# A change to a kernel

A Trainium2 kernel in Tile for eight cores. Each change is traced through the code before it is run; then its result is given, and at the end why.

## The inputs

From the reference program:

~~~python
kernel_name = 'mk_early_fusion_d2_tok_img1024_r4_016a52'
~~~

The reference program's inputs, by name, type and shape, before any split over the cores:

~~~text
x: bfloat16 [32, 3, 96, 96]
txt: bfloat16 [32, 32, 256]
L0_tok_w: bfloat16 [256, 768]
L0_tok_b: bfloat16 [256]
L0_tok_cls_token: bfloat16 [256]
L0_tok_pos: bfloat16 [37, 256]
L0_attn_WQ: bfloat16 [256, 256]
L0_attn_bQ: bfloat16 [256]
L0_attn_WK: bfloat16 [256, 256]
L0_attn_bK: bfloat16 [256]
L0_attn_WV: bfloat16 [256, 256]
L0_attn_bV: bfloat16 [256]
L0_attn_WO: bfloat16 [16, 256]
L0_attn_bO: bfloat16 [256]
L0_ffn_Wr: bfloat16 [256, 8]
L0_ffn_br: bfloat16 [8]
L0_ffn_W1: bfloat16 [8, 256, 512]
L0_ffn_b1: bfloat16 [8, 512]
L0_ffn_W2: bfloat16 [8, 512, 256]
L0_ffn_b2: bfloat16 [8, 256]
L1_attn_c_attn_w: bfloat16 [256, 768]
L1_attn_c_attn_b: bfloat16 [768]
L1_attn_c_proj_w: bfloat16 [256, 256]
L1_attn_c_proj_b: bfloat16 [256]
L1_ffn_w1: bfloat16 [1024, 256]
L1_ffn_conv_w: bfloat16 [1024, 1, 3]
L1_ffn_conv_b: bfloat16 [1024]
L1_ffn_w2: bfloat16 [256, 1024]
~~~

## The kernel

This version passes the check below.

~~~python
from contextlib import ExitStack
import concourse.bass as bass
import concourse.tile as tile
from concourse import mybir
F32 = mybir.dt.float32
BF = mybir.dt.bfloat16
I16 = mybir.dt.int16
ACT = mybir.ActivationFunctionType
ALU = mybir.AluOpType
AX = mybir.AxisListType
ENG = mybir.EngineType
PSUM = bass.MemoryType.PSUM
S = 69
NB = 4
nb = NB
T = nb * S
TT = 92
NT = T // TT
MAGIC = 12582912.0
CORES = ("core_a", "core_b", "hbm")
def input_shard_spec():
    return {"x": (CORES, None, None, None), "txt": (CORES, None, None)}
def kernel(tc, ins, outs):
    with ExitStack() as st:
        cst = st.enter_context(tc.tile_pool(name="cst", bufs=1))
        wk = st.enter_context(tc.tile_pool(name="wk", bufs=2))
        ps = [st.enter_context(tc.tile_pool(name=f"ps{g}", bufs=n, space=PSUM)) for g, n in enumerate((7, 1))]
        _body(tc, tc.nc, ins, outs[0], cst, wk, ps)
def _body(tc, nc, ins, out, cst, wk, pss):
    act, dve, pe, pool, sp = nc.scalar, nc.vector, nc.tensor, nc.gpsimd, nc.sync
    n = [0]
    def ct(shape, dt=BF):
        n[0] += 1
        return cst.tile(shape, dt, name=f"c{n[0]}", tag=f"c{n[0]}")
    cur = [0]
    def mm():
        return pss[cur[0]].tile([128, 512], F32, name="mm", tag="mm")
    def mmb():
        return pss[cur[0]].tile([128, 1024], BF, name="mmb", tag="mm")
    def wt(name, shape, dt=F32, bufs=1):
        return wk.tile(shape, dt, name=name, tag=f"{name}{cur[0]}", bufs=bufs)
    def on(g, fn, *a):
        was, cur[0] = cur[0], g
        r = fn(*a)
        cur[0] = was
        return r
    act.preload_act_table_set("natural_log_exp_and_others")
    X = cst.tile([48, 24, 96], BF, name="X", tag="X")
    x = ins["x"]
    wtok = ct([128, 2, 768])
    txt = ct([128, 256])
    pos = ct([37, 256])
    va_ = ct([12, 128])
    vb_ = ct([48, 128])
    def xload(eng, b, c):
        eng.dma_start(out=X[16 * c:16 * c + 16, 6 * b:6 * b + 6, :],
                      in_=x[b, c, :, :].rearrange("(r y) w -> y r w", y=16))
    def rows(eng, t, r0, k, off, cnt):
        eng.dma_start(out=t[r0:r0 + cnt, :], in_=ins[k][off:off + 128 * cnt].rearrange("(r f) -> r f", f=128))
    def kp(k):
        return ins[k][:, :].rearrange("(t p) f -> p t f", p=128)
    wnat = ct([128, 2, 3, 256])
    sp.dma_start(out=wtok[:], in_=kp("L0_tok_w"))
    for c in range(3):
        xload(sp, 0, c)
        xload(pool, 2, c)
    for c in range(3):
        xload(sp, 1, c)
        xload(pool, 3, c)
    rows(pool, va_, 0, "L0_tok_b", 0, 2)
    rows(pool, va_, 2, "L0_tok_cls_token", 0, 2)
    sp.dma_start(out=pos[:], in_=ins["L0_tok_pos"][:, :])
    sp.dma_start(out=txt[:], in_=ins["txt"][:, :, :].rearrange("b t d -> (b t) d"))
    rows(sp, va_, 4, "L0_attn_bQ", 0, 2)
    rows(sp, va_, 6, "L0_attn_bK", 0, 2)
    for i, k in enumerate(("WQ", "WK", "WV")):
        sp.dma_start(out=wnat[:, :, i, :], in_=kp("L0_attn_" + k))
    rows(sp, va_, 8, "L0_attn_bV", 0, 2)
    rows(sp, va_, 10, "L0_attn_bO", 0, 2)
    wo = ct([128, 256])
    sp.dma_start(out=wo[:], in_=ins["L0_attn_WO"][:, :].unsqueeze(0).to_broadcast([8, 16, 256]))
    wr = ct([128, 2, 8])
    sp.dma_start(out=wr[:], in_=kp("L0_ffn_Wr"))
    br = ct([1, 8])
    sp.dma_start(out=br[:], in_=ins["L0_ffn_br"][:].rearrange("(o f) -> o f", o=1))
    b2 = ct([8, 256])
    sp.dma_start(out=b2[:], in_=ins["L0_ffn_b2"][:, :])
    sp.dma_start(out=vb_[8:40, :], in_=ins["L0_ffn_b1"][:, :].rearrange("e (c f) -> (e c) f", f=128))
    rows(sp, vb_, 0, "L1_attn_c_attn_b", 0, 6)
    rows(sp, vb_, 6, "L1_attn_c_proj_b", 0, 2)
    rows(sp, vb_, 40, "L1_ffn_conv_b", 0, 8)
    w1n = ct([128, 8, 256])
    sp.dma_start(out=w1n[:], in_=kp("L1_ffn_w1"))
    w2n = ct([128, 2, 1024])
    sp.dma_start(out=w2n[:], in_=kp("L1_ffn_w2"))
    cw = ct([128, 8, 3])
    sp.dma_start(out=cw[:], in_=ins["L1_ffn_conv_w"][:, :, :].rearrange("(t p) o f -> p t (o f)", p=128))
    W1 = ct([128, 8, 2, 512])
    W2 = ct([128, 8, 4, 256])
    wnat1 = ct([128, 2, 3, 256])
    wp1 = ct([128, 2, 256])
    for q in range(4):
        e0 = 2 * q
        sp.dma_start(out=W1[:, e0:e0 + 2].rearrange("p e t f -> p (e t) f"),
                     in_=ins["L0_ffn_W1"][e0:e0 + 2, :, :].rearrange("e (t p) f -> p (e t) f", p=128))
        sp.dma_start(out=W2[:, e0:e0 + 2].rearrange("p e t f -> p (e t) f"),
                     in_=ins["L0_ffn_W2"][e0:e0 + 2, :, :].rearrange("e (t p) f -> p (e t) f", p=128))
    sp.dma_start(out=wnat1[:].rearrange("p t a f -> p t (a f)"), in_=kp("L1_attn_c_attn_w"))
    sp.dma_start(out=wp1[:], in_=kp("L1_attn_c_proj_w"))
    idf = ct([128, 128], F32)
    dve.memset(idf[:], 0.0)
    pool.affine_select(out=idf[:], in_=idf[:], compare_op=ALU.not_equal, fill=1.0, base=0,
                       pattern=[[-1, 128]], channel_multiplier=1)
    idb = ct([128, 128])
    dve.tensor_copy(idb[:], idf[:])
    mean_m = ct([128, 128])
    dve.memset(mean_m[:], 1.0 / 256.0)
    onesf = ct([128, 128], F32)
    dve.memset(onesf[:], 1.0)
    monesf = ct([128, 128], F32)
    dve.memset(monesf[:], -1.0)
    oner = ct([1, T])
    dve.memset(oner[:], 1.0)
    zer = ct([1, 512])
    dve.memset(zer[:], 0.0)
    eps = ct([128, 1], F32)
    dve.memset(eps[:], 1e-5)
    VA = {}
    for l in range(2):
        for b in range(NB):
            v = ct([S, 16, 17])
            dve.memset(v[:, :, 16:17], 1.0)
            VA[l, b] = v
    def padw(src, i, eng):
        d = ct([128, 2, 16, 32])
        dve.memset(d[:], 0.0)
        eng.tensor_copy(d[:, :, :, 0:16], src[:, :, i, :].rearrange("p t (h d) -> p t h d", d=16))
        return d
    wT = cst.tile([48, 2, 16, 128], BF, name="wT", tag="wT")
    for dt in range(2):
        v = wtok[:, dt, :].rearrange("p (cy x) -> p x cy", x=16)
        for r in range(2):
            ps = mmb()
            for px in range(8):
                pe.transpose(ps[0:48, px * 128:px * 128 + 128], v[:, 8 * r + px], idb[:])
            (act.copy if r else dve.tensor_copy)(wT[:, dt, 8 * r:8 * r + 8].rearrange("p a f -> p (a f)"), ps[0:48, :])
    vT = ct([128, 12], F32)
    ps = mmb()
    pe.transpose(ps[:, 0:12], va_[:], idb[0:12, 0:12])
    dve.tensor_copy(vT[:], ps[:, 0:12])
    hT = ct([128, 2, nb, S], F32)
    posb = ct([128, 2, 37], F32)
    for dt in range(2):
        ps = mmb()
        pe.transpose(ps[:, 0:37], pos[:, dt * 128:dt * 128 + 128], idb[0:37, 0:37])
        dve.tensor_scalar(posb[:, dt, 1:37], ps[:, 1:37], vT[:, dt:dt + 1], None, ALU.add)
        dve.tensor_scalar(posb[:, dt, 0:1], ps[:, 0:1], vT[:, 2 + dt:3 + dt], None, ALU.add)
        ps = mmb()
        pe.transpose(ps[:, 0:128], txt[:, dt * 128:dt * 128 + 128], idb[:])
        dve.tensor_copy(hT[:, dt, :, 0:1], posb[:, dt, 0:1].unsqueeze(1).to_broadcast([128, nb, 1]))
        act.copy(hT[:, dt, :, 37:69], ps[:, 0:128].rearrange("p (b t) -> p b t", b=4))
    Xv = X[:].rearrange("p r (w s) -> p r w s", s=16)
    for dt in range(2):
        ps = mm()
        for px in range(16):
            pe.matmul(ps[:, 0:36 * nb], lhsT=wT[:, dt, px], rhs=Xv[:, :, :, px], start=px == 0, stop=px == 15)
        dve.tensor_tensor(hT[:, dt, :, 1:37], ps[:, 0:36 * nb].rearrange("p (b n) -> p b n", b=nb),
                          posb[:, dt, 1:37].unsqueeze(1).to_broadcast([128, nb, 36]), ALU.add)
    selp = ct([128, 2, 4, 32])
    dve.memset(selp[:], 0.0)
    dve.tensor_copy(selp[:, :, :, 0:16], idb[:].rearrange("p (s i d) -> p s i d", s=2, i=4))
    def padcols(cols, cnt, d):
        ps = mm()
        for s in range(2):
            pe.matmul(ps[:, s * cnt:s * cnt + cnt], lhsT=selp[:, s].rearrange("p i d -> p (i d)"), rhs=cols,
                      start=True, stop=True)
        return lambda: dve.tensor_copy(d[:], ps[:, 0:2 * cnt].rearrange("p (s k) -> p k s", s=2))
    wpf0 = lambda kt, dt: wo[:, dt * 128:dt * 128 + 128]
    wpf1 = lambda kt, dt: wp1[:, kt, dt * 128:dt * 128 + 128]
    def cvec(wfn, bcols, ocols, oscale, c):
        ps = mm()
        for dt in range(2):
            for kt in range(2):
                pe.matmul(ps[:, dt:dt + 1], lhsT=wfn(kt, dt), rhs=bcols[:, kt:kt + 1], start=kt == 0, stop=kt == 1)
        return lambda: dve.scalar_tensor_tensor(c[:], ocols, oscale, ps[:, 0:2], ALU.mult, ALU.add)
    rsum = ct([S, 2, NB, 16], F32)
    RS = {(l, b): rsum[:, l, b] for l in range(2) for b in range(NB)}
    def warm(k):
        ps = mm()
        for _ in range(k):
            pe.matmul(ps[:], lhsT=idb[:], rhs=wnat[:, 0].rearrange("p a f -> p (a f)")[:, 0:512], start=True, stop=True)
    def layernorm(h, fill):
        hb = wt("hb", [128, 2, T], BF)
        sq = wt("sq", [128, 2, T], BF)
        for kt in range(2):
            act.activation(sq[:, kt], h[:, kt], ACT.Square)
            dve.tensor_copy(hb[:, kt], h[:, kt])
        pm, pq = mm()[:, 0:T], mm()[:, 0:T]
        for src, p in ((hb, pm), (sq, pq)):
            for kt in range(2):
                pe.matmul(p, lhsT=mean_m[:], rhs=src[:, kt], start=kt == 0, stop=kt == 1)
        if fill:
            warm(fill)
        m2 = wt("m2", [128, T])
        act.activation(m2[:], pm, ACT.Square)
        var = wt("var", [128, T])
        dve.scalar_tensor_tensor(var[:], m2[:], -1.0, pq, ALU.mult, ALU.add)
        act.activation(var[:], var[:], ACT.Ln, bias=eps[:])
        rs = wt("rs", [128, T], BF)
        act.activation(rs[:], var[:], ACT.Exp, scale=-0.5)
        xc = wt("xc", [128, 2, T], BF)
        dve.tensor_tensor(xc[:], h, pm.unsqueeze(1).to_broadcast([128, 2, T]), ALU.subtract)
        xn = wt("xn", [128, 2, T], BF)
        dve.tensor_tensor(xn[:], xc[:], rs[:].unsqueeze(1).to_broadcast([128, 2, T]), ALU.mult)
        return xn
    def exp_true_max(E, KT, Q1, i, c0, fill):
        sc = mm()
        p0 = 32 * i
        for j in range(4):
            pe.matmul(sc[0:S, j * S:j * S + S], lhsT=Q1[p0:p0 + 32, j, c0:c0 + S],
                      rhs=KT[p0:p0 + 32, j, c0:c0 + S], start=True, stop=True)
        s = wt("safes", [S, 4, S])
        act.activation(s[:].rearrange("p j k -> p (j k)"), sc[0:S, 0:4 * S], ACT.Copy, scale=0.25)
        pool.affine_select(out=s[:], in_=s[:], compare_op=ALU.is_ge, fill=fill, base=0,
                           pattern=[[0, 4], [-1, S]], channel_multiplier=1)
        m = wt("safem", [S, 4])
        dve.tensor_reduce(m[:], s[:], AX.X, ALU.max)
        dve.tensor_tensor(s[:], s[:], m[:].unsqueeze(2).to_broadcast([S, 4, S]), ALU.subtract)
        eb = wt("safee", [S, 4, S], BF)
        act.activation(eb[:], s[:], ACT.Exp)
        ps = mmb()
        for j in range(4):
            pe.transpose(ps[0:S, j * 128:j * 128 + S], eb[:, j], idb[0:S, 0:S])
        dve.tensor_copy(E[:, i], ps[0:S, 0:512].rearrange("p (j q) -> p j q", j=4)[:, :, 0:S])
    def attention(h, l, wq, wk_, bqk, wv, wpf, cv, safe, bubble=None):
        xn = layernorm(h, 0 if l else 6)
        late = bubble() if bubble else []
        if l:
            hc = wt("hc", [128, 2, T], F32)
            for dt in range(2):
                pool.tensor_tensor(hc[:, dt], h[:, dt], cv[:, dt:dt + 1].to_broadcast([128, T]), ALU.add)
            hk = wt("hk", [TT, NT, 256])
            mv = wt("mv", [TT, NT, 2])
            am = wt("am", [TT, NT])
            rs = wt("frs", [TT, NT])
            xqT = wt("xqT", [128, 2, T], BF)
            hps = []
            for t in range(NT):
                ps = mm()
                for dt in range(2):
                    pe.transpose(ps[0:TT, dt * 128:dt * 128 + 128], hc[:, dt, t * TT:t * TT + TT], idf[:])
                hps.append(ps)
            def put(t):
                act.copy(hk[:, t], hps[t][0:TT, 0:256])
            late = late + [lambda t=t: put(t) for t in range(NT)]
        Q1 = wt("Q1", [128, 4, T], BF)
        KT = wt("KT", [128, 4, T], BF)
        for j in range(4):
            for w, dst, r in ((wq, Q1, 0), (wk_, KT, 2)):
                ps = mm()
                for kt in range(2):
                    pe.matmul(ps[:, 0:T], lhsT=w[:, kt, 4 * j:4 * j + 4].rearrange("p h d -> p (h d)"),
                              rhs=xn[:, kt], start=kt == 0, stop=kt == 1)
                bias = bqk[:, r + j // 2, j % 2:j % 2 + 1]
                if r:
                    act.activation(dst[:, j], ps[:, 0:T], ACT.Identity, bias=bias)
                else:
                    dve.tensor_scalar(dst[:, j], ps[:, 0:T], bias, None, ALU.add)
            if late:
                late.pop(0)()
        while late:
            late.pop(0)()
        zT = wt("zT", [128, 2, T], BF)
        Es, av_, zns = {}, {}, {}
        def scores(b):
            c0 = b * S
            E = Es[b] = wt("E", [S, 4, 4, S], BF, 3)
            for i in range(4):
                if safe:
                    exp_true_max(E, KT, Q1, i, c0, -1e30 if l else -1e5)
                    continue
                sc = mm()
                p0 = 32 * i
                for j in range(4):
                    pe.matmul(sc[0:S, j * S:j * S + S], lhsT=KT[p0:p0 + 32, j, c0:c0 + S],
                              rhs=Q1[p0:p0 + 32, j, c0:c0 + S], start=True, stop=True)
                act.activation(E[:, i].rearrange("p j q -> p (j q)"), sc[0:S, 0:4 * S], ACT.Exp, scale=0.25)
                pool.affine_select(out=E[:, i], in_=E[:, i], compare_op=ALU.is_ge, fill=0.0, base=0,
                                   pattern=[[0, 4], [1, S]], channel_multiplier=-1)
        def values(b):
            ps = mm()
            for kt in range(2):
                pe.matmul(ps[0:S, 0:256], lhsT=xn[:, kt, b * S:b * S + S], rhs=wv(kt), start=kt == 0, stop=kt == 1)
            dve.tensor_copy(VA[l, b][:, :, 0:16], ps[0:S, 0:256].rearrange("p (h d) -> p h d", d=16))
        def weighted(b):
            E, va = Es[b], VA[l, b]
            ps = mm()
            for i in range(4):
                for j in range(4):
                    h16 = 4 * j + i
                    pe.matmul(ps[0:S, h16 * 17:h16 * 17 + 17], lhsT=E[:, i, j, :], rhs=va[:, h16, :],
                              start=True, stop=True)
            av = ps[0:S, 0:272].rearrange("p (h d) -> p h d", d=17)
            r = (wt("safer", [S, 16]) if safe else RS[l, b])[:]
            dve.reciprocal(r, av[:, :, 16])
            zn = zns[b] = wt("zn", [S, 16, 16], BF, 2)
            dve.tensor_tensor(zn[:], av[:, :, 0:16], r.unsqueeze(2).to_broadcast([S, 16, 16]), ALU.mult)
        def turn(b):
            ps = mmb()
            for kt in range(2):
                pe.transpose(ps[:, kt * 128:kt * 128 + S],
                             zns[b][:, 8 * kt:8 * kt + 8].rearrange("p h d -> p (h d)"), idb[0:S, 0:S])
            act.copy(zT[:, :, b * S:b * S + S], ps[:, 0:256].rearrange("p (k q) -> p k q", k=2)[:, :, 0:S])
        am1, ai, sc, qi, xq = (wt(k, sh, dt) for k, sh, dt in (
            ("am1", [TT, NT], F32), ("ai", [TT, NT], F32), ("asc", [TT, NT], F32), ("fqi", [TT, NT, 256], I16),
            ("xq", [TT, NT, 256], BF))) if l else [None] * 5
        fxs = {}
        def stats(t):
            ps = mm()
            for kt in range(2):
                pe.matmul(ps[0:TT, 0:256], lhsT=zT[:, kt, t * TT:t * TT + TT], rhs=wp1[:, kt],
                          start=kt == 0, stop=kt == 1)
            dve.tensor_tensor(hk[:, t], ps[0:TT, 0:256], hk[:, t], ALU.add)
            st6 = wt("st6", [TT, 6], F32, 2)
            dve.bn_stats(st6[:], hk[:, t])
            dve.bn_aggr(mv[:, t], st6[:])
        def centre(t):
            fx = fxs[t] = wt("fx", [TT, 256], F32, 2)
            act.activation(fx[:], hk[:, t], ACT.Identity, scale=-1.0, bias=mv[:, t, 0:1])
            act.activation(rs[:, t:t + 1], mv[:, t, 1:2], ACT.Ln, bias=eps[0:TT])
            act.activation(rs[:, t:t + 1], rs[:, t:t + 1], ACT.Exp, scale=-0.5)
        def quant(t):
            w = slice(t, t + 1)
            dve.tensor_reduce(am[:, w], fxs[t][:], AX.X, ALU.max, apply_absolute_value=True)
            dve.tensor_scalar(am1[:, w], am[:, w], rs[:, w], 1e-5, ALU.mult, ALU.max)
            dve.reciprocal(ai[:, w], am1[:, w])
            dve.tensor_scalar(ai[:, w], ai[:, w], rs[:, w], 127.0, ALU.mult, ALU.mult)
            dve.tensor_scalar(sc[:, w], am1[:, w], mns[0:TT, 0:1], 1.0 / 127.0, ALU.mult, ALU.mult)
            dve.tensor_scalar(qi[:, t], hk[:, t], mv[:, t, 0:1], ai[:, w], ALU.subtract, ALU.mult)
            dve.tensor_scalar(xq[:, t], qi[:, t], sc[:, w], None, ALU.mult)
        def quant_turn(t):
            ps = mmb()
            for kt in range(2):
                pe.transpose(ps[:, kt * 128:kt * 128 + TT], xq[:, t, kt * 128:kt * 128 + 128], idb[0:TT, 0:TT])
            act.copy(xqT[:, :, t * TT:t * TT + TT],
                     ps[:, 0:256].rearrange("p (k q) -> p k q", k=2)[:, :, 0:TT])
        for it in range(nb + 2):
            if it < nb:
                scores(it)
                values(it)
            if 0 < it <= nb:
                weighted(it - 1)
            if 1 < it <= nb + 1:
                turn(it - 2)
            if l:
                if it == 4:
                    stats(0)
                if it == 5:
                    centre(0)
                    stats(1)
                    stats(2)
                    centre(1)
                    centre(2)
                    dummy = wt("dummy", [1, 1])
                    act.activation(dummy[:], eps[0:1], ACT.Silu)
                    warm(4)
                    for t in range(NT):
                        quant(t)
                        quant_turn(t)
                        if t < NT - 1:
                            warm(2)
        if l:
            return hk, xqT
        hn = wt("hn", [128, 2, T], F32, 2)
        for dt in range(2):
            ps = mm()
            for kt in range(2):
                pe.matmul(ps[:, 0:T], lhsT=wpf(kt, dt), rhs=zT[:, kt], start=kt == 0, stop=kt == 1)
            dve.scalar_tensor_tensor(hn[:, dt], ps[:, 0:T], cv[:, dt:dt + 1], h[:, dt], ALU.add, ALU.add)
        return hn[:]
    def moe(h, extra):
        xn = layernorm(h, 6)
        ps = mm()
        lg = ps[0:TT, 0:NT * 8].rearrange("p (b e) -> p b e", e=8)
        for t in range(NT):
            pe.matmul(lg[:, t], lhsT=oner[0:1, 0:TT], rhs=br[0:1, :], start=True, stop=False)
            for kt in range(2):
                pe.matmul(lg[:, t], lhsT=xn[:, kt, t * TT:t * TT + TT], rhs=wr[:, kt], start=False, stop=kt == 1)
        hid = {}
        def hidden(e, c):
            ps = mm()
            for kt in range(2):
                pe.matmul(ps[:, 0:T], lhsT=W1[:, e, kt, c * 128:c * 128 + 128], rhs=xn[:, kt],
                          start=kt == 0, stop=kt == 1)
            hr = wt("hr", [128, T], BF, 10)
            o = 8 + 4 * e + c
            act.activation(hr[:], ps[:, 0:T], ACT.Relu, bias=vB[:, o:o + 1])
            hid[e, c] = hr[:]
        mx = wt("mx", [TT, NT])
        dve.tensor_reduce(mx[:], lg, AX.X, ALU.max)
        d = wt("d", [TT, NT, 8])
        dve.tensor_tensor(d[:], lg, mx[:].unsqueeze(2).to_broadcast([TT, NT, 8]), ALU.subtract)
        ex = wt("ex", [TT, NT, 8])
        act.activation(ex[:], d[:], ACT.Exp)
        w = wt("w", [TT, NT, 8])
        dve.scalar_tensor_tensor(w[:], d[:], 0.0, prio[:], ALU.is_ge, ALU.mult)
        wm = wt("wm", [TT, NT])
        dve.tensor_reduce(wm[:], w[:], AX.X, ALU.max)
        oh = wt("oh", [TT, NT, 8])
        dve.tensor_tensor(oh[:], w[:], wm[:].unsqueeze(2).to_broadcast([TT, NT, 8]), ALU.is_equal)
        se = wt("se", [TT, NT])
        dve.tensor_reduce(se[:], ex[:], AX.X, ALU.add)
        pm = wt("pm", [TT, NT])
        dve.reciprocal(pm[:], se[:])
        gt = wt("gt", [TT, NT, 8], BF)
        dve.tensor_tensor(gt[:], oh[:], pm[:].unsqueeze(2).to_broadcast([TT, NT, 8]), ALU.mult)
        for c in range(4):
            hidden(0, c)
        ps = mmb()
        for t in range(NT):
            pe.transpose(ps[0:8, t * 128:t * 128 + TT], gt[:, t], idb[0:TT, 0:TT])
        gT = wt("gT", [8, NT, TT], BF)
        act.copy(gT[:], ps[0:8, 0:NT * 128].rearrange("p (b q) -> p b q", b=NT)[:, :, 0:TT])
        gTf = gT[:].rearrange("p b q -> p (b q)")
        gb = wt("gb", [128, 8, T], BF)
        def gate(e):
            ps = mm()
            pe.matmul(ps[:, 0:T], lhsT=sel[:, e], rhs=gTf, start=True, stop=True)
            act.copy(gb[:, e], ps[:, 0:T])
        gate(0)
        gate(1)
        y = [mm()[:, 0:T] for _ in range(2)]
        then = []
        for e in range(8):
            if e < 6:
                gate(e + 2)
            for c in range(4):
                hg = wt("hg", [128, T], BF, 6)
                if e < 7:
                    hidden(e + 1, c)
                dve.tensor_tensor(hg[:], hid[e, c], gb[:, e], ALU.mult)
                for dt in range(2):
                    pe.matmul(y[dt], lhsT=W2[:, e, c, dt * 128:dt * 128 + 128], rhs=hg[:],
                              start=e + c == 0, stop=e == 7 and c == 3)
            if e == 6:
                for dt in range(2):
                    pe.matmul(y[dt], lhsT=b2[:, dt * 128:dt * 128 + 128], rhs=gTf, start=False, stop=False)
            for f in then:
                f()
            then = [g for g in [on(1, f) for f in extra.get(e, ())] if g]
        for f in then:
            f()
        hn = wt("hn", [128, 2, T], F32, 2)
        for dt in range(2):
            dve.tensor_tensor(hn[:, dt], y[dt], h[:, dt], ALU.add)
        return hn[:]
    q = cst.tile([128, 2, 2048], BF, name="q", tag="wT")
    wabs = ct([128, 2, 2], F32)
    mns = ct([128, 2], F32)
    th = ct([128, 2, 2], F32)
    w1T = ct([128, 8, 2, 128])
    w2T = ct([128, 8, 2, 128])
    flat = [w[:].rearrange("p a f -> p (a f)") for w in (w1n, w2n)]
    qv = [q[:, 0].rearrange("p (m k d) -> p m k d", m=8, k=2), q[:, 1].rearrange("p (t m d) -> p m t d", t=2, m=8)]
    def wq_abs(i, half):
        dve.tensor_scalar(q[:, i], flat[i], 0.0, 0.0, ALU.min if half else ALU.max, ALU.add,
                          accum_out=wabs[:, i, half:half + 1])
    def wq_mean(i):
        ps = mm()
        for half, m in enumerate((onesf, monesf)):
            pe.matmul(ps[:, 0:1], lhsT=m[:], rhs=wabs[:, i, half:half + 1], start=half == 0, stop=half == 1)
        def thresholds():
            dve.tensor_scalar(mns[:, i:i + 1], ps[:, 0:1], 1.0 / 262144.0, 1e-5, ALU.mult, ALU.max)
            dve.tensor_scalar(th[:, i, 0:1], mns[:, i:i + 1], 0.5, None, ALU.mult)
            dve.tensor_scalar(th[:, i, 1:2], mns[:, i:i + 1], -0.5, None, ALU.mult)
            dve.tensor_scalar(q[:, i], flat[i], th[:, i, 0:1], None, ALU.is_gt)
        return thresholds
    def wq_sign(i):
        junk = cst.tile([128, 2304], BF, name="junk", tag="X")[:, 0:2048]
        dve.tensor_scalar(junk, flat[i], th[:, i, 1:2], None, ALU.is_lt)
        pool.tensor_tensor(q[:, i], q[:, i], junk, ALU.subtract)
    def wq_turn(i, r):
        ps = mmb()
        for k in range(8):
            m, kt = divmod(r * 8 + k, 2)
            pe.transpose(ps[:, k * 128:k * 128 + 128], qv[i][:, m, kt], idb[:])
        dst = (w1T, w2T)[i][:, 4 * r:4 * r + 4].rearrange("p m k d -> p (m k d)")
        return lambda: dve.tensor_copy(dst, ps[:])
    def conv_diag():
        for m in range(8):
            pool.tensor_tensor(dg[:, 3 * m:3 * m + 3], idb[:].unsqueeze(1).to_broadcast([128, 3, 128]),
                               cw[:, m].unsqueeze(2).to_broadcast([128, 3, 128]), ALU.mult)
    mine = ct([TT, NT, 256])
    def ffn2(hk, xqT, send, aside):
        u = wt("u", [128, 8, T], BF)
        pb = wt("pb", [128, 4, T], BF)
        zps = {}
        def up(m):
            ps = mm()
            for kt in range(2):
                pe.matmul(ps[:, 0:T], lhsT=w1T[:, m, kt], rhs=xqT[:, kt], start=kt == 0, stop=kt == 1)
            zp = zps[m] = wt("zp", [128, nb, S + 2], BF, 4)
            pool.memset(zp[:, :, 0:S + 2:S + 1], 0.0)
            (act.copy if m % 2 else dve.tensor_copy)(zp[:, :, 1:S + 1], ps[:, 0:T].rearrange("p (b q) -> p b q", b=nb))
        def conv(m):
            ps = mm()
            for j in range(3):
                pe.matmul(ps[:, 0:T], lhsT=dg[:, 3 * m + j], rhs=zps[m][:, :, j:j + S], start=j == 0, stop=j == 2)
            act.activation(u[:, m], ps[:, 0:T], ACT.Silu, bias=vB[:, 40 + m:41 + m])
            if m % 2:
                dve.tensor_reduce(pb[:, m // 2], u[:, m - 1:m + 1].rearrange("p m t -> p t m"), AX.X, ALU.max,
                                  apply_absolute_value=True)
                if m > 1:
                    dve.tensor_tensor(pb[:, m // 2], pb[:, m // 2 - 1], pb[:, m // 2], ALU.max)
        for m in range(10):
            if m < 8:
                up(m)
            if m > 1:
                conv(m - 2)
            if aside and m > 2:
                on(1, aside.pop(0))
        ps = mmb()
        for t in range(NT):
            pe.transpose(ps[0:TT, t * 128:t * 128 + 128], pb[:, 3, t * TT:t * TT + TT], idb[:])
        warm(4)
        am = wt("bm", [TT, NT])
        dve.tensor_reduce(am[:], ps[0:TT, 0:NT * 128].rearrange("p (b q) -> p b q", b=NT), AX.X, ALU.max)
        am1 = wt("bm1", [TT, NT])
        dve.tensor_scalar(am1[:], am[:], 1e-5, 1.0 / 127.0, ALU.max, ALU.mult)
        ai = wt("bi", [TT, NT])
        dve.reciprocal(ai[:], am1[:])
        di = wt("di", [TT, NT, TT])
        dve.tensor_tensor(di[:], idf[0:TT, 0:TT].unsqueeze(1).to_broadcast([TT, NT, TT]),
                          ai[:].unsqueeze(2).to_broadcast([TT, NT, TT]), ALU.mult)
        bc = mm()
        pe.matmul(bc[:, 0:T], lhsT=onesf[0:TT, :], rhs=di[:].rearrange("p b q -> p (b q)"), start=True, stop=True)
        warm(4)
        sc = wt("bsc", [TT, NT])
        qi = wt("qi", [128, 8, T], I16)
        hq = wt("hq", [128, 8, T], BF)
        o = []
        for t in range(NT):
            w = slice(t * TT, t * TT + TT)
            dve.tensor_tensor(qi[:, :, w], u[:, :, w], bc[:, w].unsqueeze(1).to_broadcast([128, 8, TT]), ALU.mult)
            (act.copy if t == 1 else dve.tensor_copy)(hq[:, :, w], qi[:, :, w])
            if t == 0:
                dve.tensor_scalar(sc[:], am1[:], mns[0:TT, 1:2], None, ALU.mult)
            ps = mm()
            for m in range(8):
                pe.matmul(ps[0:TT, 0:256], lhsT=hq[:, m, w], rhs=w2T[:, m].rearrange("p k d -> p (k d)"),
                          start=m == 0, stop=m == 7)
            o.append(ps)
        for t in range(NT):
            dve.scalar_tensor_tensor(mine[:, t], o[t][0:TT, 0:256], sc[:, t:t + 1], hk[:, t], ALU.mult, ALU.add)
            send(t)
    def run(safe):
        h = attention(hT[:].rearrange("p t b q -> p t (b q)"), 0, wq0, wk0, bqk0, lambda kt: wnat[:, kt, 2, :],
                      wpf0, cv0, safe)
        if not safe:
            on(1, late_consts)
        h = moe(h, {} if safe else {
            0: [lambda: wq_abs(0, 0), conv_diag], 1: [lambda: wq_abs(0, 1)],
            2: [lambda: wq_mean(0), lambda: wq_abs(1, 0)], 3: [lambda: wq_abs(1, 1), lambda: pad_weights(0)],
            4: [lambda: wq_sign(0), lambda: wq_mean(1)], 5: [lambda: pad_weights(1), layer1_bias],
            6: [lambda: wq_sign(1), lambda: wq_turn(0, 0)], 7: [lambda: wq_turn(0, 1)]})
        with tc.collective(replica_groups=[list(range(8))], shared_outs=[every[:], cnts[:]], sems=NT + 1) as cc:
            hk, xqT = attention(h, 1, wq1, wk1, bqk1, lambda kt: wnat1[:, kt, 2, :], wpf1, cv1, safe,
                                None if safe else lambda: [wq_turn(1, 0), wq_turn(1, 1)])
            def send(t):
                cc.remote_dma_broadcast_einops(every[:, t], mine[:, t], remote_sem=cc.sems[t],
                                               repeat="R p f -> S p R f")
                cc.wait_inc(cc.sems[t], 16, acquire=[every[:, t]])
                for eng, p0, p1 in ((sp, 0, 80), (act, 80, TT)):
                    eng.dma_start(out=o[p0:p1, :, t], in_=every[p0:p1, t])
            def count():
                okt = wt("okt", [S, 128])
                rv = rsum[:].rearrange("p l b h -> p (l b h)")
                dve.tensor_scalar(okt[:], rv, 1e-20, None, ALU.is_ge)
                dve.scalar_tensor_tensor(okt[:], rv, 1e20, okt[:], ALU.is_le, ALU.mult)
                dve.tensor_reduce(cnt[:], okt[:], AX.X, ALU.add)
                cc.remote_dma_broadcast_einops(cnts[:], cnt[:], remote_sem=cc.sems[NT], repeat="R p f -> S p R f")
                cc.wait_inc(cc.sems[NT], 16, acquire=[cnts[:]])
            def total():
                ps = mm()
                pe.matmul(ps[0:1, 0:8], lhsT=onesf[0:S, 0:1], rhs=cnts[:, :, 0], start=True, stop=True)
                tot = wt("tot", [1, 1])
                dve.tensor_reduce(tot[:], ps[0:1, 0:8], AX.X, ALU.add)
                dve.tensor_copy(cnti[:], tot[:])
            none = lambda: None
            ffn2(hk, xqT, send, [] if safe else [count, none, none, none, none, none, total])
    cnt = ct([S, 1], F32)
    cnts = ct([S, 8, 1], F32)
    every = ct([TT, NT, 8, 256])
    o = out[:, :, :].rearrange("n s d -> (n s) d").rearrange("(r t p) d -> p r t d", t=NT, p=TT)
    cur[0] = 0
    bqk0 = ct([128, 4, 2], F32)
    vTb = ct([128, 12])
    dve.tensor_copy(vTb[:], vT[:])
    padcols(vTb[:, 4:8], 4, bqk0)()
    wq0, wk0 = padw(wnat, 0, dve), padw(wnat, 1, dve)
    cv0 = ct([128, 2], F32)
    cvec(wpf0, vTb[:, 8:10], vT[:, 10:12], 16.0, cv0)()
    cur[0] = 0
    vB = ct([128, 48], F32)
    vBb = ct([128, 8])
    sel = ct([8, 8, 128])
    prio = ct([TT, NT, 8], F32)
    dg = ct([128, 24, 128])
    dve.memset(sel[:], 0.0)
    pool.affine_select(out=sel[:], in_=sel[:], compare_op=ALU.not_equal, fill=1.0, base=0,
                       pattern=[[-1, 8], [0, 128]], channel_multiplier=1)
    pool.iota(prio[:], pattern=[[0, NT], [-1, 8]], base=8, channel_multiplier=0,
              allow_small_or_imprecise_dtypes=True)
    l1 = [ct([128, 2, 16, 32]) for _ in range(2)]
    for t in l1:
        dve.memset(t[:], 0.0)
    wq1, wk1 = l1
    bqk1 = ct([128, 4, 2], F32)
    cv1 = ct([128, 2], F32)
    cnti = ct([1, 1], mybir.dt.int32)
    def late_consts():
        ps = mmb()
        pe.transpose(ps[:, 0:48], vb_[:], idb[0:48, 0:48])
        dve.tensor_copy(vB[:], ps[:, 0:48])
        dve.tensor_copy(vBb[:], vB[:, 0:8])
    def pad_weights(i):
        dve.tensor_copy(l1[i][:, :, :, 0:16], wnat1[:, :, i, :].rearrange("p t (h d) -> p t h d", d=16))
    def layer1_bias():
        a, b = padcols(vBb[:, 0:4], 4, bqk1), cvec(wpf1, vBb[:, 4:6], vB[:, 6:8], 1.0, cv1)
        def both():
            a()
            b()
        return both
    with tc.manual_schedule(engines={ENG.PE, ENG.Activation, ENG.DVE, ENG.Pool}):
        run(False)
    good = nc.values_load(cnti[0:1, 0:1], min_val=0, max_val=8 * S * 128)
    with tc.If(good < 8 * S * 128):
        with tc.manual_schedule(engines={ENG.PE, ENG.Activation, ENG.DVE, ENG.Pool}):
            run(True)
~~~

## The check

Each version is built for the chip and then run in the instruction-level simulator with its race detector on. The run must end, and the outputs must be finite and agree with the reference within bounds. A version can fail by a data race, a semaphore race, a deadlock, NaN or inf, wrong values, a read of memory that it has not written, or a refusal by the build. The simulator fills memory that was never written with NaN and refuses most reads of bytes that still belong to an earlier tile. Tile gives a tile its slot at its first write; tiles of one tag take their slots in the order in which the code first writes them, while other ready work may be reordered; a deadlock over slots is found when the kernel is built.

## Change 1, to the kernel above

~~~diff
--- before.py
+++ after.py
@@ -44,7 +44,14 @@
         r = fn(*a)
         cur[0] = was
         return r
-    act.preload_act_table_set("natural_log_exp_and_others")
+    order = tc.manual_schedule(engines={ENG.PE, ENG.Activation, ENG.DVE, ENG.Pool})
+    order.__enter__()
+    idf = ct([128, 128], F32)
+    dve.memset(idf[:], 0.0)
+    pool.affine_select(out=idf[:], in_=idf[:], compare_op=ALU.not_equal, fill=1.0, base=0,
+                       pattern=[[-1, 128]], channel_multiplier=1)
+    idb = ct([128, 128])
+    dve.tensor_copy(idb[:], idf[:])
     X = cst.tile([48, 24, 96], BF, name="X", tag="X")
     x = ins["x"]
     wtok = ct([128, 2, 768])
@@ -60,23 +67,22 @@
     def kp(k):
         return ins[k][:, :].rearrange("(t p) f -> p t f", p=128)
     wnat = ct([128, 2, 3, 256])
-    sp.dma_start(out=wtok[:], in_=kp("L0_tok_w"))
-    for c in range(3):
-        xload(sp, 0, c)
-        xload(pool, 2, c)
-    for c in range(3):
-        xload(sp, 1, c)
-        xload(pool, 3, c)
+    for dt in range(2):
+        (act if dt else sp).dma_start(out=wtok[:, dt], in_=ins["L0_tok_w"][dt * 128:dt * 128 + 128, :])
+    for b in range(NB):
+        for c in range(3):
+            xload((sp, sp, act, pool)[b], b, c)
+    act.preload_act_table_set("natural_log_exp_and_others")
+    sp.dma_start(out=pos[:], in_=ins["L0_tok_pos"][:, :])
     rows(pool, va_, 0, "L0_tok_b", 0, 2)
     rows(pool, va_, 2, "L0_tok_cls_token", 0, 2)
-    sp.dma_start(out=pos[:], in_=ins["L0_tok_pos"][:, :])
+    rows(pool, va_, 4, "L0_attn_bQ", 0, 2)
+    rows(pool, va_, 6, "L0_attn_bK", 0, 2)
+    rows(pool, va_, 8, "L0_attn_bV", 0, 2)
+    rows(pool, va_, 10, "L0_attn_bO", 0, 2)
     sp.dma_start(out=txt[:], in_=ins["txt"][:, :, :].rearrange("b t d -> (b t) d"))
-    rows(sp, va_, 4, "L0_attn_bQ", 0, 2)
-    rows(sp, va_, 6, "L0_attn_bK", 0, 2)
     for i, k in enumerate(("WQ", "WK", "WV")):
         sp.dma_start(out=wnat[:, :, i, :], in_=kp("L0_attn_" + k))
-    rows(sp, va_, 8, "L0_attn_bV", 0, 2)
-    rows(sp, va_, 10, "L0_attn_bO", 0, 2)
     wo = ct([128, 256])
     sp.dma_start(out=wo[:], in_=ins["L0_attn_WO"][:, :].unsqueeze(0).to_broadcast([8, 16, 256]))
     wr = ct([128, 2, 8])
@@ -107,12 +113,6 @@
                      in_=ins["L0_ffn_W2"][e0:e0 + 2, :, :].rearrange("e (t p) f -> p (e t) f", p=128))
     sp.dma_start(out=wnat1[:].rearrange("p t a f -> p t (a f)"), in_=kp("L1_attn_c_attn_w"))
     sp.dma_start(out=wp1[:], in_=kp("L1_attn_c_proj_w"))
-    idf = ct([128, 128], F32)
-    dve.memset(idf[:], 0.0)
-    pool.affine_select(out=idf[:], in_=idf[:], compare_op=ALU.not_equal, fill=1.0, base=0,
-                       pattern=[[-1, 128]], channel_multiplier=1)
-    idb = ct([128, 128])
-    dve.tensor_copy(idb[:], idf[:])
     mean_m = ct([128, 128])
     dve.memset(mean_m[:], 1.0 / 256.0)
     onesf = ct([128, 128], F32)
@@ -121,8 +121,6 @@
     dve.memset(monesf[:], -1.0)
     oner = ct([1, T])
     dve.memset(oner[:], 1.0)
-    zer = ct([1, 512])
-    dve.memset(zer[:], 0.0)
     eps = ct([128, 1], F32)
     dve.memset(eps[:], 1e-5)
     VA = {}
@@ -131,11 +129,12 @@
             v = ct([S, 16, 17])
             dve.memset(v[:, :, 16:17], 1.0)
             VA[l, b] = v
+    padq = [ct([128, 2, 16, 32]) for _ in range(2)]
+    for t in padq:
+        pool.memset(t[:], 0.0)
     def padw(src, i, eng):
-        d = ct([128, 2, 16, 32])
-        dve.memset(d[:], 0.0)
-        eng.tensor_copy(d[:, :, :, 0:16], src[:, :, i, :].rearrange("p t (h d) -> p t h d", d=16))
-        return d
+        eng.tensor_copy(padq[i][:, :, :, 0:16], src[:, :, i, :].rearrange("p t (h d) -> p t h d", d=16))
+        return padq[i]
     wT = cst.tile([48, 2, 16, 128], BF, name="wT", tag="wT")
     for dt in range(2):
         v = wtok[:, dt, :].rearrange("p (cy x) -> p x cy", x=16)
@@ -203,13 +202,12 @@
             warm(fill)
         m2 = wt("m2", [128, T])
         act.activation(m2[:], pm, ACT.Square)
+        xc = wt("xc", [128, 2, T], BF)
+        dve.tensor_tensor(xc[:], h, pm.unsqueeze(1).to_broadcast([128, 2, T]), ALU.subtract)
         var = wt("var", [128, T])
         dve.scalar_tensor_tensor(var[:], m2[:], -1.0, pq, ALU.mult, ALU.add)
-        act.activation(var[:], var[:], ACT.Ln, bias=eps[:])
         rs = wt("rs", [128, T], BF)
-        act.activation(rs[:], var[:], ACT.Exp, scale=-0.5)
-        xc = wt("xc", [128, 2, T], BF)
-        dve.tensor_tensor(xc[:], h, pm.unsqueeze(1).to_broadcast([128, 2, T]), ALU.subtract)
+        pool.tensor_scalar(rs[:], var[:], 1e-5, -0.5, ALU.add, ALU.pow)
         xn = wt("xn", [128, 2, T], BF)
         dve.tensor_tensor(xn[:], xc[:], rs[:].unsqueeze(1).to_broadcast([128, 2, T]), ALU.mult)
         return xn
@@ -327,8 +325,7 @@
         def centre(t):
             fx = fxs[t] = wt("fx", [TT, 256], F32, 2)
             act.activation(fx[:], hk[:, t], ACT.Identity, scale=-1.0, bias=mv[:, t, 0:1])
-            act.activation(rs[:, t:t + 1], mv[:, t, 1:2], ACT.Ln, bias=eps[0:TT])
-            act.activation(rs[:, t:t + 1], rs[:, t:t + 1], ACT.Exp, scale=-0.5)
+            pool.tensor_scalar(rs[:, t:t + 1], mv[:, t, 1:2], 1e-5, -0.5, ALU.add, ALU.pow)
         def quant(t):
             w = slice(t, t + 1)
             dve.tensor_reduce(am[:, w], fxs[t][:], AX.X, ALU.max, apply_absolute_value=True)
@@ -606,14 +603,14 @@
     sel = ct([8, 8, 128])
     prio = ct([TT, NT, 8], F32)
     dg = ct([128, 24, 128])
-    dve.memset(sel[:], 0.0)
+    pool.memset(sel[:], 0.0)
     pool.affine_select(out=sel[:], in_=sel[:], compare_op=ALU.not_equal, fill=1.0, base=0,
                        pattern=[[-1, 8], [0, 128]], channel_multiplier=1)
     pool.iota(prio[:], pattern=[[0, NT], [-1, 8]], base=8, channel_multiplier=0,
               allow_small_or_imprecise_dtypes=True)
     l1 = [ct([128, 2, 16, 32]) for _ in range(2)]
     for t in l1:
-        dve.memset(t[:], 0.0)
+        pool.memset(t[:], 0.0)
     wq1, wk1 = l1
     bqk1 = ct([128, 4, 2], F32)
     cv1 = ct([128, 2], F32)
@@ -631,8 +628,8 @@
             a()
             b()
         return both
-    with tc.manual_schedule(engines={ENG.PE, ENG.Activation, ENG.DVE, ENG.Pool}):
-        run(False)
+    run(False)
+    order.__exit__(None, None, None)
     good = nc.values_load(cnti[0:1, 0:1], min_val=0, max_val=8 * S * 128)
     with tc.If(good < 8 * S * 128):
         with tc.manual_schedule(engines={ENG.PE, ENG.Activation, ENG.DVE, ENG.Pool}):
~~~

### Trace

1. Hunks in order.
 - The top hunk opens `order = tc.manual_schedule(...)` by hand for PE, Activation, DVE and Pool. It moves `idf`/`idb` to the front.
 - Loads: `wtok` is split over `sp` and `act`. The X loads go to sp, sp, act, pool by `b`. The table preload now follows them. `pos` comes earlier, and all six `va_` row pairs go to `pool`.
 - The old `idf`/`idb` block and `zer` are deleted.
 - `padq`: two [128,2,16,32] BF tiles are zeroed on Pool, and `padw` fills them.
 - `layernorm`: `xc` is hoisted, and Ln/Exp is replaced by a Pool `tensor_scalar` (add, pow).
 - `centre`: the same replacement into `rs[:, t:t + 1]`.
 - The `sel` and `l1` memsets move to Pool.
 - `run(False)` sits under the outer schedule, and `order.__exit__` follows it.

2. `wtok` split. The old view "(t p) f -> p t f" puts row t*128+p at [p,t]. The new load puts `ins["L0_tok_w"][dt * 128:dt * 128 + 128, :]`, shape [128,768], into `wtok[:, dt]`. For dt=0 these are rows 0..127, for dt=1 rows 128..255. All 256 rows land in the same places. The issuers are SP and ACT, both HWDGE. `sp` carried this dtype pair before, so no cast is introduced by moving half to ACT.

3. X loads. `(sp, sp, act, pool)[b]` with b=0..3 and c=0..2 gives 12 calls. The first writes X[0:16,0:6], a middle one (b=2,c=1) writes X[16:32,12:18], and the last (b=3,c=2) writes X[32:48,18:24]. Every partition 0..47 and row 0..23 is covered once. The patch matmuls read `Xv` after all twelve, and Tile places the waits per tile, whichever queue carried each load.

4. `va_` rows. r0 = 0,2,4,6,8,10 with cnt 2 fills partitions 0..11. The reader `pe.transpose(ps[:, 0:12], va_[:], idb[0:12, 0:12])` stands later in the code. Nothing is left as NaN.

5. Are removed names still read? `zer` has no other use in the printed code. `idf`/`idb` are now defined before every reader, among them the `wT` transposes, `selp`, `conv_diag` and `di`. `eps` stays, read by the `dummy` Silu. `ct` numbering shifts, but each tag is still unique because `n[0]` only grows.

6. Could fixed program order over the setup deadlock? Each of the four listed engines now runs in code order, so a hang needs an instruction that waits on something later in the code. The DVE memset of `idf` precedes the Pool `affine_select`, which precedes the DVE copy to `idb`. ACT first issues its wtok half and three X loads, which wait on no computed tile, then the preload, then copies that need `wtok`. Pool issues its select, X loads and row loads, then the `padq` memsets. No edge points backward.

7. PSUM slots during setup. Pool 0 has 7 slots. The `wT` loop takes four tiles, each followed by its copy before the next `mmb()`. The `vT` tile and the two tiles per `dt` are likewise evacuated in place. `padcols(...)()` and `cvec(...)()` call their closures at once. No tile's last reader lies behind a later tile needing its slot, so each reuse has an earlier release.

8. Tags shared by two tiles. `q` shares tag "wT"; its first write is `wq_abs(0, 0)` in the MoE at e=0, after every read of `wT` by the patch matmuls. `junk` shares tag "X"; its first write is `wq_sign(0)` at e=4, after the patch matmuls read `Xv`. The outer schedule does not change that order.

9. `padw`. `padq[i]` is [128,2,16,32]; Pool zeroes it all, then DVE writes columns 0:16 of each head. `padw(wnat, 0, dve)` and `padw(wnat, 1, dve)` return distinct tiles. The cross-engine write-after-write is on one tile, where Tile draws the edge. Zero columns 16:32 survive, so the 32-row score contractions stay clean.

10. `sel` and `l1`. Pool memset, then Pool `affine_select` on `sel`: does the Q7 hazard apply? The Trainium skill's GPSIMD page warns that consecutive Pool instructions do not order different cores. Here both touch the same 8 partitions at the same positions, all owned by core 0, and Tile tracks the dependency besides. `l1` is filled by DVE in `pad_weights` at e=3 and e=5, far later.

11. The Pool operation in `layernorm`: `pool.tensor_scalar(rs[:], var[:], 1e-5, -0.5, ALU.add, ALU.pow)`. `var` is an F32 SBUF tile and `rs` a BF SBUF tile, so the Trainium skill's PSUM page, which bars GpSimd from PSUM, is respected. The PSUM operands `pm` and `pq` are read only by ACT and DVE. Shapes are [128,276] on both sides. The value is (var+1e-5)^-0.5, equal to exp(-0.5·ln(var+1e-5)). A base of zero or less would give a bad value, but the old Ln had the same domain, and the bias 1e-5 remains. The skill does not say whether `pow` is offered on this engine; nothing printed speaks against it, and this is the main remaining exposure.

12. `xc` hoist. It reads `h` and `pm` only, both complete. ACT's Square and DVE's subtract both read `pm`'s bank, a pair the Trainium skill calls a collision when simultaneous, reads included. Tile's bank tracking serializes two engines on one PSUM tile, and Square comes first in code. DVE then reads `m2` after `xc`. `pq` is the one PSUM input of the `var` operation, `m2` being SBUF.

13. Pool order around the new operation. In layer 1, `wq_sign` and `conv_diag` stand ahead on Pool, all fed by earlier instructions. The `hc` adds follow `layernorm`. In `scores`, Pool selects come after. Every dependency is earlier in code.

14. `centre`. For t=0,1,2 Pool reads `mv[:, t, 1:2]` from `bn_aggr`, F32 [92,1], and writes `rs[:, t:t + 1]` in `frs`, F32. `quant(t)` uses `rs[:, w]` as a per-partition scalar after all three are in code order. For t=0, `centre(0)` follows `stats(0)` at it=4. Columns 0..2 are all written before reading.

15. Table sets. With Ln gone, ACT uses Square, Copy, Identity, Relu, Exp, then Silu. A load before an activation needing another set is inserted by the compiler, so the moved preload affects time only. It also costs no wait.

16. Exit. `order.__exit__(None, None, None)` comes before `values_load` and `tc.If`, which is where the old `with` ended. The retry opens its own schedule afterwards, so none are nested. `run(True)` reuses `wq0`, `wk0`, whose tiles are live.

17. Space: `zer` (1 KiB per partition) goes away, and the two `padq` tiles replace the two that `padw` made. No growth.

18. Weighing: no access is left unwritten and no backward wait was found. The riskiest new access is the Pool `tensor_scalar` with pow on `var`; its SBUF operands and the dependency from `dve.scalar_tensor_tensor(var[:], ...)` close ordering and memory legality. The remaining risk is a build refusal of that operation, or an ordering problem in the wider schedule. The forecast is that the version passes.

Verdict before the run: it passes the check (chance of passing: 82 in 100).

### Result

The version was refused by the build.

~~~text
AssertionError: tensor_scalar on nc.gpsimd: op0=add and op1=pow must each be one of bypass, add, subtract, mult, max, min, is_equal, is_gt, is_ge, is_le, is_lt, the Pool engine's TENSOR_SCALAR op set (neuron-cc: NCC_IXCG966 "Instruction engine check failed (Pool)"; a bit-vector op pair is a Vector-engine-only form there, NCC_IBIR766). not_equal and the bit-vector ops run on nc.vector.tensor_scalar; divide, pow, mod and abs_max on neither engine's tensor_scalar
~~~

## Trying a fix

The message names `tensor_scalar` on `nc.gpsimd` with op0=add and op1=pow. Pool's listed set holds add but not pow, and the last sentence says that pow runs on neither engine's `tensor_scalar`, so moving the call to `dve` is no cure. Change 1 put this pair in two places: `pool.tensor_scalar(rs[:], var[:], ...)` in `layernorm`, and `pool.tensor_scalar(rs[:, t:t + 1], mv[:, t, 1:2], ...)` in `centre`. Layer 0 calls `layernorm` first, so likely that call stopped the build, and `centre` would stop it next. Step 11 saw the exposure but judged that nothing spoke against it. A repair must supply (v + 1e-5)^-0.5 with accepted operations at both places. The kernel's ACT pair, `Ln` with bias `eps` and then `Exp` with scale -0.5, does that; the `xc` hoist and the rest of the change can stay.

~~~diff
--- before.py
+++ after.py
@@ -208,5 +208,6 @@
         dve.scalar_tensor_tensor(var[:], m2[:], -1.0, pq, ALU.mult, ALU.add)
         rs = wt("rs", [128, T], BF)
-        pool.tensor_scalar(rs[:], var[:], 1e-5, -0.5, ALU.add, ALU.pow)
+        act.activation(var[:], var[:], ACT.Ln, bias=eps[:])
+        act.activation(rs[:], var[:], ACT.Exp, scale=-0.5)
         xn = wt("xn", [128, 2, T], BF)
         dve.tensor_tensor(xn[:], xc[:], rs[:].unsqueeze(1).to_broadcast([128, 2, T]), ALU.mult)
@@ -326,5 +327,6 @@
             fx = fxs[t] = wt("fx", [TT, 256], F32, 2)
             act.activation(fx[:], hk[:, t], ACT.Identity, scale=-1.0, bias=mv[:, t, 0:1])
-            pool.tensor_scalar(rs[:, t:t + 1], mv[:, t, 1:2], 1e-5, -0.5, ALU.add, ALU.pow)
+            act.activation(rs[:, t:t + 1], mv[:, t, 1:2], ACT.Ln, bias=eps[0:TT])
+            act.activation(rs[:, t:t + 1], rs[:, t:t + 1], ACT.Exp, scale=-0.5)
         def quant(t):
             w = slice(t, t + 1)
~~~

Both pow calls are gone, and the four ACT instructions are forms that the passing kernel used on the same tiles. `eps` is written in the setup, before `layernorm` and `centre` run, and no tile is added, so space is unchanged. In ACT's fixed order each waits only on earlier instructions. The remaining risk is a fault that the refusal hid, in the wider manual schedule, the moved loads or the Pool memsets. The setup's dependencies all point forward, so a pass is likely. Chance of passing: 85 in 100.

The patched version passed the check.

The run confirms that the build accepts both `Ln`/`Exp` pairs and that the version passes with the wider schedule, the moved loads, the Pool memsets and the `xc` hoist kept; it was not run on a chip. The patch cures the fault for the check. It gives up the move of the two inverse square roots from ACT to Pool. No other `ALU.pow` is printed. Neither hunk was tested alone.

## Why change 1 failed

An engine's `tensor_scalar` takes only operations of that engine's set; the rule comes from the build's message, which names the two operations and no dtype, shape or memory of the operands. The first kernel never met it here: both inverse square roots were activations, `ACT.Ln` with the bias `eps` and then `ACT.Exp` with `scale=-0.5`, so no `pow` was asked of any engine. The place of `xc` has no part in the refusal.

On a chip. The build refuses this version, so no program exists and nothing reaches a chip.

The trace in hindsight. Step 11 went wrong. It checked the memory, dtype and shape of the failing line, called the operation "the main remaining exposure", and then let "nothing printed speaks against it" carry the forecast. Step 14 passed the second `pow` line on shape, dtype and ordering, without asking whether the operation is allowed. Step 18 named the right instruction but settled only "ordering and memory legality"; it kept build refusal as a residual risk, and its forecast of a pass was wrong.

The printed code gave a warning, not proof: no `ALU.pow` appears in the first kernel, on any engine, and its Pool `tensor_tensor` calls use only `ALU.add`, `ALU.subtract` and `ALU.mult`. An unproven operation at two places deserved a much lower chance. The exact set had to be known from the builder's rules.

Step 12, on the `xc` hoist, holds: the patched version keeps the hoist and passes.

To carry over. When a change moves arithmetic onto Pool's `tensor_scalar`, check each of its two operations against that instruction's allowed set, apart from operand memory and dtype; `pow` is outside it, and by the message is on Vector's `tensor_scalar` no more than on Pool's.
